# A change to a kernel

A Trainium2 kernel in raw Bass. Each change is traced through the code before it is run; then its result is given, and at the end why.

## The kernel

This version passes the check below. Parts that the changes do not touch are left out, as marked.

~~~python
from contextlib import ExitStack
import concourse.bass as bass
from concourse import mybir
F32 = mybir.dt.float32
F32R = mybir.dt.float32r
ALU = mybir.AluOpType
ACT = mybir.ActivationFunctionType
AX_X = mybir.AxisListType.X
P = 128
HEADS = 16
GROUP = 4
# ... lines 12 to 21 stand in the diff
    HD = D // HEADS
    KC = D // P
    NT = B
    NG = NT // GROUP
    N = GROUP * L
    SQ = 4
    R = N // 8
    HV = HD + 1
    assert L == P and D == KC * P and HD == 16 and HEADS == 16 and NT % GROUP == 0 and R == 64
    STEPS = NT + LAG["ffn"]
    with ExitStack() as es:
        def sb(name, shape, dt=F32):
            return es.enter_context(nc.sbuf_tensor(name, shape, dt))
        def ps(name):
            return es.enter_context(nc.psum_tensor(name, [P, 512], F32))
        def sem(name):
            return es.enter_context(nc.semaphore(name))
# ... lines 39 to 45 stand in the diff
        x1_t = sb("x1_t", [P, 2, 2, KC * L], F32R)
        nat = sb("nat", [P, 6, N])
        q_z = sb("q_z", [P, 2, 2, HEADS, R])
        k_z = sb("k_z", [P, 2, GROUP, HEADS, R])
        v_z = sb("v_z", [P, 2, GROUP, HV, R])
        shifted = sb("shifted", [P, 2, 256])
        probs_t = sb("probs_t", [P, 2, 16, 2, HEADS])
        row_max = sb("row_max", [P, 16])
        recip = sb("recip", [P, 16])
        attn = sb("attn", [P, 256])
        attn_t = sb("attn_t", [P, 2, HEADS, R])
        attn_in = sb("attn_in", [P, 2, KC, N])
        stats = sb("stats", [P, 4, 6])
        mv = sb("mv", [P, 4, 2])
        ln_c = sb("ln_c", [P, 4, 3])
        neg_half = sb("neg_half", [P, 1])
        ident = sb("ident", [P, P])
        ones_f = sb("ones_f", [P, P])
        in_class = sb("in_class", [P, 8])
        is_low = sb("is_low", [P, 1])
        half_bias = sb("half_bias", [P, 2])
        wq_t = sb("wq_t", [P, 2, KC, D], F32R)
        wk_t = sb("wk_t", [P, 2, KC, D], F32R)
        wv_t = sb("wv_t", [P, 2, KC, D], F32R)
        wo_t = sb("wo_t", [P, KC * D])
        wf_t = sb("wf_t", [P, KC * D], F32R)
        bo_row = sb("bo_row", [P, D])
        bo_gated = sb("bo_gated", [P, D])
        bias_col = sb("bias_col", [P, 3 * KC])
        gates = sb("gates", [P, 2])
        gates_t = sb("gates_t", [P, 2])
        scal = sb("scal", [P, 8])
        p_tr = ps("p_tr")
        p_proj = [ps("p_proj0"), ps("p_proj1")]
        p_score = ps("p_score")
        p_tx = ps("p_tx")
        p_value = ps("p_value")
        p_out = ps("p_out")
        p_ffn = ps("p_ffn")
        p_turn, p_x1t = p_tx[:, 0:256], p_tx[:, 256:512]
        w_loaded = sems("w_loaded", 5)
# ... lines 87 to 93 stand in the diff
        k_stacked = sems("k_stacked", 2)
        v_stacked = sems("v_stacked", 2)
# ... lines 96 to 102 stand in the diff
        wo_ordered = sem("wo_ordered")
        w_transposed = sem("w_transposed")
        w_hi = sem("w_hi")
        abs_summed = sem("abs_summed")
        abs_total = sem("abs_total")
        setup_chain = sem("setup_chain")
        w_ready = sem("w_ready")
        gates_tanh = sem("gates_tanh")
        bo_ready = sem("bo_ready")
        stats1 = sem("stats1")
        mv1 = sem("mv1")
        stats2 = sem("stats2")
        mv2 = sem("mv2")
        ln1_chain = sem("ln1_chain")
        ln2_chain = sem("ln2_chain")
        xn_ready = sem("xn_ready")
        x1n_ready = sem("x1n_ready")
        bias_added = sem("bias_added")
        xc_turned = sem("xc_turned")
        xc_hi = sem("xc_hi")
        xc_lo = sem("xc_lo")
# ... lines 124 to 129 left out
        exp_done = sem("exp_done")
# ... lines 131 to 134 left out
        out_done = sem("out_done")
        x1_ready = sem("x1_ready")
        x1_turned = sem("x1_turned")
        x1_hi = sem("x1_hi")
        x1_lo = sem("x1_lo")
        ffn_done = sem("ffn_done")
        y_ready = sem("y_ready")
        weights = [wq, wk, wv, wo, wf]
        w_raw = [attn_t[:, i // 2, 8 * (i % 2):8 * (i % 2) + 8, :].rearrange("p i r -> p (i r)").rearrange(
# ... lines 144 to 151 stand in the diff
            if dram is attn_dram:
                return dram[g:g + 1, :, :].rearrange("a p m -> (a p m)")
            n = NT // 2 // NG
            return dram[n * g:n * g + n, :, :, :].rearrange("a m p r -> (a m p r)")
        def chunk_rows(dram, g, c):
            return scratch(dram, g).rearrange("(k c p r) -> c p k r", k=8, c=KC, r=R)[c, :, :, :]
        def class_rows(dram, g, first, n):
            return scratch(dram, g).rearrange("(n f) -> n f", n=P)[first:first + n, :]
        def at(s, stage):
            n = s - LAG[stage]
            return n if 0 <= n < NT else None
        def begun(s, stage):
            return max(0, min(NT, s - LAG[stage] + 1))
        block = es.enter_context(nc.Block())
        @block.sync
        def _(sp):
            def load_x(t):
                if t >= 8:
                    sp.wait_ge(xn_ready, t - 7)
                if t >= SLOTS:
# ... lines 172 to 180 stand in the diff
                for i, b in enumerate((bq, bk, bv)):
                    for c in range(KC):
                        if i < 2:
                            col = b.rearrange("(i c d a) -> c d i a", c=KC, i=HEADS, a=1)[c, :, :, :]
                        else:
                            col = b[c * P:c * P + P].rearrange("(p a) -> p a", a=1)
                        sp.dma_start(bias_col[:, KC * i + c:KC * i + c + 1], col,
                                     allow_slow_non_contiguous=True).then_inc(bias_loaded, 16)
            def load_gates():
                sp.dma_start(bo_row[:, :], bo.rearrange("(a d) -> a d", a=1).to_broadcast([P, D])
                             ).then_inc(gates_loaded, 16)
                for i, g in enumerate((g_xattn, g_ffn)):
                    sp.dma_start(gates[:, i:i + 1],
                                 g.rearrange("(a d) -> a d", a=1).to_broadcast([P, 1])).then_inc(gates_loaded, 16)
            def read_q(g):
                sp.wait_ge(nat_written[0], 32 * (g + 1))
                if g >= 2:
                    sp.wait_ge(scored, GROUP * (g - 1))
                else:
                    sp.wait_ge(q_zeroed, g + 1)
                for a in range(2):
                    sp.dma_start(q_z[64 * a:64 * a + 64, g % 2, a, :, :].rearrange("p i r -> p (i r)"),
                                 class_rows(q_dram, g, 64 * a, 64)).then_inc(q_stacked[g % 2], 16)
            def read_k(g):
                sp.wait_ge(nat_written[1], 32 * (g + 1))
# ... lines 206 to 212 stand in the diff
                        sp.dma_start(k_z[h:h + 16, g % 2, b, :, :].rearrange("p i r -> p (i r)"),
                                     class_rows(k_dram, g, h, 16)).then_inc(k_stacked[g % 2], 16)
            def read_v(g):
                sp.wait_ge(nat_written[2], 32 * (g + 1))
                if g >= 2:
                    sp.wait_ge(value_done, GROUP * (g - 1))
                else:
                    sp.wait_ge(v_zeroed, 6 * (g + 1))
                for b in range(GROUP):
                    sp.dma_start(v_z[32 * b:32 * b + 32, g % 2, b, 0:HD, :].rearrange("p d r -> p (d r)"),
                                 class_rows(v_dram, g, 32 * b, 32)).then_inc(v_stacked[g % 2], 16)
            def write_attn(g):
                sp.wait_ge(attn_turned, GROUP * (g + 1))
                sp.dma_start(attn_dram[g, :, :], attn_t[:, g % 2, :, :].rearrange("p i r -> p (i r)")
                             ).then_inc(attn_written, 16)
            def read_attn(g):
                sp.wait_ge(attn_written, 16 * (g + 1))
                if g >= 2:
                    sp.wait_ge(out_done, GROUP * (g - 1))
                for c in range(KC):
                    sp.dma_start(attn_in[:, g % 2, c, :].rearrange("p (k r) -> p k r", r=R),
                                 chunk_rows(attn_dram, g, c)).then_inc(attn_loaded[g % 2], 16)
            def store(f):
# ... lines 236 to 261 stand in the diff
            load_weight(0)
            load_x(1)
            load_x(2)
            load_c(2)
            load_x(3)
            load_c(3)
            load_biases()
            for s in range(STEPS + 1):
                step(s)
            for i in range(4):
                sp.wait_ge(y_stored[i], 16 * (NT // 4))
        @block.gpsimd
        def _(pool):
            pool.memset(ident[:, :], 0.0).then_inc(const_ready, 1)
# ... lines 276 to 278 left out
            pool.affine_select(out=ident[:, :], in_=ident[:, :], compare_op=ALU.not_equal, fill=1.0, base=0,
# ... lines 280 to 286 left out
            def layer_norm(chain, src, dst, slot, t):
                c = ln_c[:, slot, :]
                nc.gpsimd.tensor_scalar(c[:, 0:1], mv[:, slot, 1:2], LN_EPS, None, ALU.add).then_inc(chain, 1)
# ... lines 290 to 292 left out
                nc.gpsimd.tensor_scalar(c[:, 2:3], mv[:, slot, 0:1], c[:, 1:2], -1.0, ALU.mult, ALU.mult
                                        ).then_inc(chain, 1)
                pool.wait_ge(chain, 3 * t + 3)
                return nc.gpsimd.tensor_scalar(dst, src, c[:, 1:2], c[:, 2:3], ALU.mult, ALU.add)
            def add_bias(o):
                if o == 0:
                    pool.wait_ge(bo_ready, 1)
                pool.wait_ge(xn_ready, o + 1)
                nc.gpsimd.tensor_tensor(x_all[:, o % SLOTS, :], x_all[:, o % SLOTS, :], bo_gated[:, :], ALU.add
                                        ).then_inc(bias_added, 1)
            def step(s):
                t = at(s, "ln1")
                if t is not None:
                    pool.wait_ge(mv1, t + 1)
                    pool.wait_ge(x_loaded[t % 8], 16 * (t // 8 + 1))
                    if t >= 2:
                        pool.wait_ge(xc_turned, t - 1)
                    layer_norm(ln1_chain, x_all[:, t % SLOTS, :], xn[:, t % 2, :], t % 2, t).then_inc(xn_ready, 1)
                o = at(s, "out")
                if o is not None:
                    pool.wait_ge(mv2, o + 1)
                    pool.wait_ge(x1_ready, o + 1)
                    if o >= 2:
                        pool.wait_ge(x1_turned, o - 1)
                    layer_norm(ln2_chain, x_all[:, o % SLOTS, :], x1n[:, o % 2, :], 2 + o % 2, o).then_inc(x1n_ready, 1)
                o = s + 2 - LAG["out"]
# ... lines 319 to 325 stand in the diff
        def _(act):
            def load_c(t):
                act.dma_start(c_in[:, t, :], ctx[t, :, :]).then_inc(c_loaded[t], 16)
            def load_weight(i):
                act.dma_start(w_raw[i], weights[i].rearrange("(c p) d -> p c d", p=P)).then_inc(w_loaded[i], 16)
# ... lines 331 to 337 stand in the diff
                src = w_bank[i][:, :]
                to = w[:, 0, :, :].rearrange("p c d -> p (c d)")
                if i < 2:
                    src = head_minor(src)
                    to = to.rearrange("p (c d i) -> p c d i", c=KC, i=HEADS)
                act.activation(to, src, ACT.Copy, scale=scale).then_inc(w_hi, 1)
            def weights_of():
                act.wait_ge(w_transposed, 4)
                act.activation(wo_t[:, :], w_bank[3][:, :], ACT.Copy).then_inc(w_hi, 1)
                act.wait_ge(gates_loaded, 48)
                act.activation(gates_t[:, :], gates[:, :], ACT.Tanh).then_inc(gates_tanh, 1)
                act.wait_ge(w_loaded[4], 16)
                act.activation(shifted[:, :, :].rearrange("p s q -> p (s q)"),
                               w_raw[4].rearrange("p c d -> p (c d)"), ACT.Abs,
                               accum_out=scal[:, 0:1]).then_inc(abs_summed, 1)
# ... lines 353 to 356 left out
            def keep_chunk(g, c):
                i = 6 * g + c
                act.wait_ge(projected, i + 1)
                if i == 0:
                    act.wait_ge(dve_const, 2)
                    act.wait_ge(bias_loaded, 16 * 3 * KC)
                if g > 0:
                    act.wait_ge(nat_written[c // KC], 32 * g)
                src, to = p_proj[i % 2][:, :], nat[:, c, :]
                if c < 2 * KC:
                    src = src.rearrange("p (q h y) -> p h q y", q=SQ, h=8)
                    to = to.rearrange("p (h q y) -> p h q y", q=SQ, h=8)
                else:
                    src = src.rearrange("p (w h y) -> p h w y", w=8, h=8)
                    to = to.rearrange("p (h w y) -> p h w y", w=8, h=8)
                act.activation(to, src, ACT.Identity, bias=bias_col[:, c:c + 1]).then_inc(nat_ready, 1)
                write_chunk(g, c)
            def step(s):
                t = at(s, "turn")
                if t is not None:
                    g = t // GROUP
                    act.wait_ge(xc_turned, t + 1)
# ... lines 379 to 388 stand in the diff
                    if e == 0:
                        act.wait_ge(dve_const, 4)
                        act.wait_ge(w_ready, 3 * KC + 1)
                    if e >= 2:
                        act.wait_ge(value_done, e - 1)
                    for half in range(2):
# ... lines 395 to 420 stand in the diff
        def _(dve):
            def fill_v(slot, half):
                dve.memset(v_z[:, slot, 2 * half:2 * half + 2, :, :], 0.0).then_inc(v_zeroed, 1)
            def ones_v(slot):
# ... lines 425 to 434 stand in the diff
                        src = src.rearrange("p (i d) -> p d i", i=HEADS)
                        hi, lo = (v.rearrange("p (d i) -> p d i", i=HEADS) for v in (hi, lo))
                    dve.scalar_tensor_tensor(out=lo, in0=src, scalar=scale, in1=hi.bitcast(F32),
                                             op0=ALU.mult, op1=ALU.subtract).then_inc(w_ready, 1)
            def small_constants():
                dve.wait_ge(bias_loaded, 16 * 3 * KC)
                dve.tensor_scalar(bias_col[:, 0:KC], bias_col[:, 0:KC], q_scale, None, ALU.mult).then_inc(dve_const, 1)
                dve.wait_ge(const_ready, 6)
                dve.tensor_reduce(is_low[:, :], in_class[:, :].rearrange("p (b s) -> p s b", s=2)[:, 1:2, :], AX_X,
                                  ALU.add).then_inc(setup_chain, 1)
                dve.wait_ge(setup_chain, 1)
                dve.tensor_scalar(half_bias[:, 0:1], is_low[:, :], MASKED, None, ALU.mult).then_inc(dve_const, 1)
                dve.tensor_scalar(half_bias[:, 1:2], is_low[:, :], -1.0, -MASKED, ALU.add, ALU.mult
                                  ).then_inc(dve_const, 1)
            def order_wo():
                dve.wait_ge(w_loaded[3], 16)
                dve.tensor_copy(wo_raw.rearrange("p c (d i) -> p c d i", i=HEADS),
                                w_raw[3].rearrange("p c (i d) -> p c d i", i=HEADS)).then_inc(wo_ordered, 1)
            def ternary_weights():
                dve.wait_ge(gates_tanh, 1)
# ... lines 455 to 461 stand in the diff
                dve.tensor_scalar(scal[:, 3:4], scal[:, 1:2], -0.5, None, ALU.mult).then_inc(setup_chain, 1)
                dve.tensor_tensor(scal[:, 4:5], scal[:, 1:2], gates_t[:, 1:2], ALU.mult).then_inc(setup_chain, 1)
                dve.wait_ge(setup_chain, 5)
                dve.wait_ge(w_transposed, 5)
                above, below = (probs_t[:, i, :, :, :].rearrange("p k x i -> p (k x i)") for i in range(2))
                dve.tensor_scalar(above, w_bank[4][:, :], scal[:, 2:3], None, ALU.is_gt).then_inc(setup_chain, 1)
                dve.tensor_scalar(below, w_bank[4][:, :], scal[:, 3:4], None, ALU.is_lt).then_inc(setup_chain, 1)
# ... lines 469 to 479 stand in the diff
                    dve.wait_ge(scored, e + 1)
                    dve.tensor_reduce(row_max[:, :], scores, AX_X, ALU.max).then_inc(max_done, 1)
                    dve.wait_ge(max_done, e + 1)
                    if e >= 2:
                        dve.wait_ge(probs_turned, e - 1)
# ... lines 485 to 524 stand in the diff
                    dve.wait_ge(value_done, v + 1)
                    dve.reciprocal(recip[:, :].rearrange("p (k a) -> p k a", a=1), out3[:, :, HD:HV]
                                   ).then_inc(recip_done, 1)
                    dve.wait_ge(recip_done, v + 1)
                    dve.tensor_tensor(attn[:, :].rearrange("p (k d) -> p k d", d=HD), out3[:, :, 0:HD],
                                      recip[:, :].rearrange("p (k a) -> p k a", a=1).to_broadcast([P, 16, HD]),
                                      ALU.mult).then_inc(attn_kept, 1)
                    g = v // GROUP
                    dve.wait_ge(attn_kept, v + 1)
                    if v == 0:
                        dve.wait_ge(w_transposed, 5)
                    if g >= 2:
# ... lines 537 to 556 stand in the diff
            for s in range(STEPS + 1):
                step(s)
        @block.tensor
        def _(pe):
            def turn_weight(i):
                pe.wait_ge(w_loaded[i], 16)
                if i == 3:
                    pe.wait_ge(wo_ordered, 1)
                w = wo_raw if i == 3 else w_raw[i]
                for kc in range(KC):
                    for oc in range(KC):
                        o = kc * D + oc * P
                        last = pe.transpose(w_bank[i][:, o:o + P], w[:, oc, kc * P:kc * P + P], ident[:, :])
                last.then_inc(w_transposed, 1)
            def scores(e):
                g, u = e // GROUP, e % GROUP
                if u == 0:
# ... lines 574 to 580 stand in the diff
                for s2 in range(2):
                    for sl in range(2):
                        for sq in range(SQ):
                            r = 16 * sq + 8 * sl + 4 * s2 + u
                            last = pe.matmul(cols[32 * sq:32 * sq + 32, s2, sl, :, :],
                                             q_z[:, g % 2, :, :, :].rearrange("p a i r -> p (a i) r")[:, :, r],
                                             k_z[:, g % 2, :, :, :].rearrange("p b i r -> p (b i) r")[:, :, r],
                                             start=True, stop=True)
                last.then_inc(scored, 1)
            def turn_probs(s, e):
                pe.wait_ge(shift_done, e + 1)
# ... lines 592 to 600 stand in the diff
            def values(v):
                g, u = v // GROUP, v % GROUP
                if u == 0:
                    pe.wait_ge(v_stacked[g % 2], 16 * GROUP * (g // 2 + 1))
                pe.wait_ge(exp_done, 2 * (v + 1))
# ... lines 606 to 612 stand in the diff
                        for sq in range(SQ):
                            r = 16 * sq + 8 * a + 4 * s2 + u
                            last = pe.matmul(cells[32 * sq:32 * sq + 32, s2, a, :, :],
                                             probs_t[:, v % 2, 8 * s2 + 2 * sq + a, :, :].rearrange("p x i -> p (x i)"),
                                             v_z[:, g % 2, :, :, :].rearrange("p b d r -> p (b d) r")[:, :, r],
                                             start=True, stop=True)
                last.then_inc(value_done, 1)
            PARTS = ((0, 0), (0, 1), (1, 0))
            def project(g, c):
# ... lines 622 to 629 stand in the diff
                    pe.wait_ge(nat_ready, i - 1)
                w, src = ((wq_t, 0), (wk_t, KC), (wv_t, KC))[c // KC]
                o = c % KC * P
                for kc in range(KC):
                    for ws, ms in PARTS:
                        last = pe.matmul(p_proj[i % 2][:, :], w[:, ws, kc, o:o + P], xc_t[:, g % 2, ms, src + kc, :],
                                         start=(kc == 0 and (ws, ms) == PARTS[0]),
                                         stop=(kc == KC - 1 and (ws, ms) == PARTS[-1]))
                last.then_inc(projected, 1)
            def step(s):
# ... lines 640 to 657 stand in the diff
                    if f >= 1:
                        pe.wait_ge(y_ready, f)
                    for kc in range(KC):
                        for part in range(2):
                            last = pe.matmul(p_ffn[:, 0:D], x1_t[:, f % 2, part, kc * L:(kc + 1) * L],
# ... lines 663 to 708 stand in the diff
        "L0_xattn_wv_w", "L0_xattn_wv_b", "L0_xattn_fo_w", "L0_xattn_fo_b", "L0_ffn_weight"]
def kernel(**inputs):
    import concourse.bacc as _bacc
    import numpy as _np
    from concourse.bass_utils import run_bass_kernel_spmd as _run
    nc = _bacc.Bacc("TRN2", target_bir_lowering=False, num_devices=1)
# ... lines 715 to 729 left out
~~~

## The check

Each version is built for the chip and then run in the instruction-level simulator with its race detector on. The run must end, and the outputs must be finite and agree with the reference within bounds. A version can fail by a data race, a semaphore race, a deadlock, NaN or inf, wrong values, a read of memory that it has not written, or a refusal by the build. The simulator fills memory that was never written with NaN and refuses most reads of bytes that still belong to an earlier tile. The race detector takes semaphore waits and drains, with what follows from them, as order. Queue order serves between TensorE's matmuls and transposes, except in the row-tile case below; on another engine it does not order a compute instruction's write after an earlier compute instruction's read, whatever the distance. It also counts as data races, when nothing orders them, two engines on one PSUM bank and 32-partition quadrant, reads included; two matmuls from different row tiles of one tiling mode into one bank and quadrant; and two Pool instructions in which different Q7 cores both read or both write the same 16 partitions, the cores being counted from each operand's start partition. A wait on an engine's compute instruction covers its earlier compute instructions. Most reads of SBUF or PSUM bytes last written under another tensor's name are refused, padding included.

## Change 1, to the kernel above

~~~diff
--- before.py
+++ after.py
@@ -12,10 +12,11 @@
 MASKED = -1e30
 LN_EPS = 1e-5
 TERNARY_EPS = 1e-5
-LAG = dict(ln1=0, turn=1, project=5, score=9, value=10, out=15, x1t=16, ffn=17)
-CHUNKS = ((0, 1), (2,), (3, 4), (5,))
+LAG = dict(ln1=0, turn=1, project=5, score=13, value=14, out=19, x1t=20, ffn=20)
+CHUNKS = ((0, 1), (2, 3), (4,), (5,))
 AHEAD = 4
-SLOTS = 24
+C_AHEAD = 2
+SLOTS = 26
 def gated_block(nc, x, ctx, g_xattn, g_ffn, wq, bq, wk, bk, wv, bv, wo, bo, wf, out, q_dram, k_dram, v_dram,
                 attn_dram):
     B, L, D = x.shape
@@ -39,7 +40,7 @@
         def sems(name, n):
             return [sem(f"{name}{i}") for i in range(n)]
         x_all = sb("x_all", [P, SLOTS, D])
-        c_in = sb("c_in", [P, 6, D])
+        c_in = sb("c_in", [P, 4, D])
         xn = sb("xn", [P, 2, D])
         x1n = sb("x1n", [P, 2, D])
         xc_t = sb("xc_t", [P, 2, 2, 2 * KC, N], F32R)
@@ -87,7 +88,7 @@
         bias_loaded = sem("bias_loaded")
         gates_loaded = sem("gates_loaded")
         x_loaded = sems("x_loaded", 8)
-        c_loaded = sems("c_loaded", 6)
+        c_loaded = sems("c_loaded", 4)
         y_stored = sems("y_stored", 4)
         nat_written = [sem("q_written"), sem("k_written"), sem("v_written")]
         q_stacked = sems("q_stacked", 2)
@@ -96,7 +97,7 @@
         attn_written = sem("attn_written")
         attn_loaded = sems("attn_loaded", 2)
         q_zeroed = sem("q_zeroed")
-        k_zeroed = sem("k_zeroed")
+        k_zeroed = sems("k_zeroed", 2)
         v_zeroed = sem("v_zeroed")
         const_ready = sem("const_ready")
         dve_const = sem("dve_const")
@@ -144,8 +145,10 @@
             "p (c d) -> p c d", c=KC) for i in range(4)]
         w_raw.append(attn_in[:, 0, 0, :].rearrange("p (c d) -> p c d", c=KC))
         wo_raw = attn_in[:, 0, 1, :].rearrange("p (c d) -> p c d", c=KC)
-        w_bank = [p_proj[0], p_proj[1], p_score, p_value, p_ffn]
+        w_bank = [p_value, p_out, p_ffn, p_tx, p_value]
         q_scale = float(HD) ** -0.5
+        def tr_bank(t):
+            return p_score if t in (1, 3) else p_tr
         def head_minor(w):
             return w.rearrange("p (c i d) -> p c d i", c=KC, i=HEADS)
         def scratch(dram, g):
@@ -172,9 +175,9 @@
                     sp.wait_ge(y_stored[t % 4], 16 * ((t - SLOTS) // 4 + 1))
                 sp.dma_start(x_all[:, t % SLOTS, :], x[t, :, :]).then_inc(x_loaded[t % 8], 16)
             def load_c(t):
-                if t >= 6:
-                    sp.wait_ge(xc_turned, t - 5)
-                sp.dma_start(c_in[:, t % 6, :], ctx[t, :, :]).then_inc(c_loaded[t % 6], 16)
+                if t >= 4:
+                    sp.wait_ge(xc_turned, t - 3)
+                sp.dma_start(c_in[:, t % 4, :], ctx[t, :, :]).then_inc(c_loaded[t % 4], 16)
             def load_weight(i):
                 sp.dma_start(w_raw[i], weights[i].rearrange("(c p) d -> p c d", p=P)).then_inc(w_loaded[i], 16)
             def load_biases():
@@ -206,7 +209,7 @@
                 if g >= 2:
                     sp.wait_ge(scored, GROUP * (g - 1))
                 else:
-                    sp.wait_ge(k_zeroed, 2 * (g + 1))
+                    sp.wait_ge(k_zeroed[g], 2)
                 for b in range(GROUP):
                     for a in range(2):
                         h = 64 * a + 16 * b
@@ -236,26 +239,26 @@
                 sp.wait_ge(y_ready, f + 1)
                 sp.dma_start(out[f, :, :], x_all[:, f % SLOTS, :]).then_inc(y_stored[f % 4], 16)
             def step(s):
-                n = s - LAG["project"]
                 a = s - LAG["value"]
-                if n >= GROUP and n % GROUP == 0 and n // GROUP <= NG:
-                    read_v(n // GROUP - 1)
                 if a >= GROUP and a % GROUP == 0 and a // GROUP <= NG:
                     read_attn(a // GROUP - 1)
                 if AHEAD <= s + AHEAD < NT:
                     load_x(s + AHEAD)
-                    load_c(s + AHEAD)
-                if s == 0:
+                if AHEAD <= s + C_AHEAD < NT:
+                    load_c(s + C_AHEAD)
+                if s == 1:
                     load_gates()
                     load_weight(3)
                     load_weight(4)
                 f = at(s - 1, "ffn")
                 if f is not None:
                     store(f)
-                if n >= 0 and n % GROUP == 1 and n // GROUP < NG:
+                n = s - LAG["project"]
+                if n >= 0 and n % GROUP == 3 and n // GROUP < NG:
                     read_q(n // GROUP)
-                if n >= 0 and n % GROUP == 3 and n // GROUP < NG:
                     read_k(n // GROUP)
+                if n >= GROUP and n % GROUP == 0 and n // GROUP <= NG:
+                    read_v(n // GROUP - 1)
                 if 0 <= a < NT and a % GROUP == GROUP - 1:
                     write_attn(a // GROUP)
             load_x(0)
@@ -319,7 +322,11 @@
                 if 0 <= o < NT:
                     add_bias(o)
                 if s == LAG["project"] + 1:
+                    pool.memset(k_z[:, 0, 2:4, :, :], 0.0).then_inc(k_zeroed[0], 1)
+                if s == LAG["project"] + 3:
                     pool.memset(q_z[:, 1, :, :, :], 0.0).then_inc(q_zeroed, 1)
+                if s == LAG["project"] + 5:
+                    pool.memset(k_z[:, 1, 0:2, :, :], 0.0).then_inc(k_zeroed[1], 1)
             for s in range(STEPS):
                 step(s)
         @block.scalar
@@ -331,7 +338,7 @@
             def fill_k(slot, half):
                 act.activation(k_z[:, slot, 2 * half:2 * half + 2, :, :].rearrange("p b i r -> p (b i r)"),
                                ones_f[:, 0:1].to_broadcast([P, 2 * HEADS * R]), ACT.Copy, scale=0.0
-                               ).then_inc(k_zeroed, 1)
+                               ).then_inc(k_zeroed[slot], 1)
             def weight_hi(i):
                 w, scale = ((wq_t, q_scale), (wk_t, 1.0), (wv_t, 1.0))[i]
                 act.wait_ge(w_transposed, i + 1)
@@ -379,10 +386,23 @@
                     if g >= 2:
                         act.wait_ge(projected, 6 * (g - 1))
                     o = t % GROUP * L
-                    act.activation(xc_t[:, g % 2, 0, :, o:o + L], p_tr[:, :].rearrange("p (b l) -> p b l", b=2 * KC),
+                    act.activation(xc_t[:, g % 2, 0, :, o:o + L], tr_bank(t)[:, :].rearrange("p (b l) -> p b l", b=2 * KC),
                                    ACT.Copy).then_inc(xc_hi, 1)
-                if 1 <= s <= 3:
-                    weight_hi(s - 1)
+                if s == 1:
+                    weight_hi(0)
+                if s == 4:
+                    weight_hi(1)
+                    weight_hi(2)
+                o = at(s, "x1t")
+                if o is not None:
+                    act.wait_ge(x1_turned, o + 1)
+                    if o >= 2:
+                        act.wait_ge(ffn_done, o - 1)
+                    act.activation(x1_t[:, o % 2, 0, :], p_x1t, ACT.Copy).then_inc(x1_hi, 1)
+                n = at(s, "project")
+                chunks = () if n is None else CHUNKS[n % GROUP]
+                for c in chunks[:1]:
+                    keep_chunk(n // GROUP, c)
                 e = at(s, "score")
                 if e is not None:
                     act.wait_ge(probs_turned, e + 1)
@@ -395,26 +415,18 @@
                         act.activation(probs_t[:, e % 2, :, half, :],
                                        p_turn.rearrange("p (k i) -> p k i", i=HEADS), ACT.Exp,
                                        bias=half_bias[:, half:half + 1]).then_inc(exp_done, 1)
-                n = at(s, "project")
-                for c in () if n is None else CHUNKS[n % GROUP]:
+                for c in chunks[1:]:
                     keep_chunk(n // GROUP, c)
-                o = at(s, "x1t")
-                if o is not None:
-                    act.wait_ge(x1_turned, o + 1)
-                    if o >= 2:
-                        act.wait_ge(ffn_done, o - 1)
-                    act.activation(x1_t[:, o % 2, 0, :], p_x1t, ACT.Copy).then_inc(x1_hi, 1)
-                if s == LAG["project"]:
+                if s == 7:
                     weights_of()
-                if s in (4, 8):
-                    fill_k(1, s // 4 - 1)
+                if s == 11:
+                    fill_k(1, 1)
             load_c(0)
             load_weight(1)
             load_c(1)
             load_weight(2)
             act.wait_ge(dve_const, 1)
             fill_k(0, 0)
-            fill_k(0, 1)
             for s in range(STEPS):
                 step(s)
         @block.vector
@@ -425,10 +437,10 @@
                 dve.wait_ge(v_zeroed, 6 * slot + 2)
                 for b in range(GROUP):
                     dve.memset(v_z[32 * b:32 * b + 32, slot, b, HD, :], 1.0).then_inc(v_zeroed, 1)
-            def weight_lo(i):
+            def weight_lo(i, chunks):
                 w, scale = ((wq_t, q_scale), (wk_t, 1.0), (wv_t, 1.0))[i]
                 dve.wait_ge(w_hi, i + 1)
-                for kc in range(KC):
+                for kc in chunks:
                     src = w_bank[i][:, kc * D:kc * D + D]
                     hi, lo = w[:, 0, kc, :], w[:, 1, kc, :]
                     if i < 2:
@@ -455,7 +467,7 @@
                 dve.wait_ge(gates_loaded, 48)
                 dve.tensor_scalar(bo_gated[:, :], bo_row[:, :], gates_t[:, 0:1], None, ALU.mult).then_inc(bo_ready, 1)
                 dve.wait_ge(abs_total, 1)
-                dve.tensor_scalar(scal[:, 1:2], p_turn[:, 0:1], 1.0 / (D * D), TERNARY_EPS, ALU.mult, ALU.max
+                dve.tensor_scalar(scal[:, 1:2], p_out[:, 0:1], 1.0 / (D * D), TERNARY_EPS, ALU.mult, ALU.max
                                   ).then_inc(setup_chain, 1)
                 dve.wait_ge(setup_chain, 2)
                 dve.tensor_scalar(scal[:, 2:3], scal[:, 1:2], 0.5, None, ALU.mult).then_inc(setup_chain, 1)
@@ -469,11 +481,19 @@
                 dve.wait_ge(setup_chain, 7)
                 dve.tensor_tensor(wf_t[:, :], above, below, ALU.subtract).then_inc(w_ready, 1)
             def step(s):
-                x1 = at(s - 1, "x1t")
-                if x1 is not None:
-                    dve.wait_ge(x1_hi, x1 + 1)
-                    dve.tensor_tensor(x1_t[:, x1 % 2, 1, :], p_x1t, x1_t[:, x1 % 2, 0, :].bitcast(F32),
-                                      ALU.subtract).then_inc(x1_lo, 1)
+                f = at(s - 1, "ffn")
+                if f is not None:
+                    dve.wait_ge(ffn_done, f + 1)
+                    dve.scalar_tensor_tensor(out=x_all[:, f % SLOTS, :], in0=p_ffn[:, 0:D], scalar=scal[:, 4:5],
+                                             in1=x_all[:, f % SLOTS, :], op0=ALU.mult, op1=ALU.add).then_inc(y_ready, 1)
+                t = at(s, "ln1")
+                if t is not None:
+                    dve.wait_ge(x_loaded[t % 8], 16 * (t // 8 + 1))
+                    if t >= 2:
+                        dve.wait_ge(xn_ready, t - 1)
+                    dve.bn_stats(stats[:, t % 2, :], x_all[:, t % SLOTS, :]).then_inc(stats1, 1)
+                    dve.wait_ge(stats1, t + 1)
+                    dve.bn_aggr(mv[:, t % 2, :], stats[:, t % 2, :]).then_inc(mv1, 1)
                 e = at(s, "score")
                 if e is not None:
                     scores = p_score[:, 0:256].rearrange("p (k j) -> p k j", j=HEADS)
@@ -485,40 +505,6 @@
                     dve.tensor_tensor(shifted[:, e % 2, :].rearrange("p (k j) -> p k j", j=HEADS), scores,
                                       row_max[:, :].rearrange("p (k a) -> p k a", a=1).to_broadcast([P, 16, HEADS]),
                                       ALU.subtract).then_inc(shift_done, 1)
-                t = at(s, "ln1")
-                if t is not None:
-                    dve.wait_ge(x_loaded[t % 8], 16 * (t // 8 + 1))
-                    if t >= 2:
-                        dve.wait_ge(xn_ready, t - 1)
-                    dve.bn_stats(stats[:, t % 2, :], x_all[:, t % SLOTS, :]).then_inc(stats1, 1)
-                    dve.wait_ge(stats1, t + 1)
-                    dve.bn_aggr(mv[:, t % 2, :], stats[:, t % 2, :]).then_inc(mv1, 1)
-                t = at(s, "turn")
-                if t is not None:
-                    o = t % GROUP * L
-                    g = t // GROUP
-                    dve.wait_ge(xc_hi, t + 1)
-                    dve.tensor_tensor(xc_t[:, g % 2, 1, :, o:o + L], p_tr[:, :].rearrange("p (b l) -> p b l", b=2 * KC),
-                                      xc_t[:, g % 2, 0, :, o:o + L].bitcast(F32), ALU.subtract).then_inc(xc_lo, 1)
-                f = at(s, "ffn")
-                if f is not None:
-                    dve.wait_ge(ffn_done, f + 1)
-                    dve.wait_ge(x1_ready, f + 1)
-                    dve.scalar_tensor_tensor(out=x_all[:, f % SLOTS, :], in0=p_ffn[:, 0:D], scalar=scal[:, 4:5],
-                                             in1=x_all[:, f % SLOTS, :], op0=ALU.mult, op1=ALU.add).then_inc(y_ready, 1)
-                o = at(s, "out")
-                if o is not None:
-                    dve.wait_ge(out_done, o + 1)
-                    dve.wait_ge(bias_added, o + 1)
-                    dve.scalar_tensor_tensor(out=x_all[:, o % SLOTS, :], in0=p_out[:, 0:D], scalar=gates_t[:, 0:1],
-                                             in1=x_all[:, o % SLOTS, :], op0=ALU.mult, op1=ALU.add).then_inc(x1_ready, 1)
-                if o is not None:
-                    dve.wait_ge(x1_ready, o + 1)
-                    if o >= 2:
-                        dve.wait_ge(x1n_ready, o - 1)
-                    dve.bn_stats(stats[:, 2 + o % 2, :], x_all[:, o % SLOTS, :]).then_inc(stats2, 1)
-                    dve.wait_ge(stats2, o + 1)
-                    dve.bn_aggr(mv[:, 2 + o % 2, :], stats[:, 2 + o % 2, :]).then_inc(mv2, 1)
                 v = at(s, "value")
                 if v is not None:
                     out3 = p_value[:, 0:16 * HV].rearrange("p (k d) -> p k d", d=HV)
@@ -537,20 +523,45 @@
                         dve.wait_ge(attn_written, 16 * (g - 1))
                     to = attn_t[:, g % 2, :, :].rearrange("p i (b l z u) -> p u z b l i", b=GROUP, l=2, z=2)
                     dve.transpose(to[:, v % GROUP, :, :, :, :], attn[:, :]).then_inc(attn_turned, 1)
-                if 1 <= s <= 3:
-                    weight_lo(s - 1)
-                if s == 3:
+                t = at(s, "turn")
+                if t is not None:
+                    o = t % GROUP * L
+                    g = t // GROUP
+                    dve.wait_ge(xc_hi, t + 1)
+                    dve.tensor_tensor(xc_t[:, g % 2, 1, :, o:o + L], tr_bank(t)[:, :].rearrange("p (b l) -> p b l", b=2 * KC),
+                                      xc_t[:, g % 2, 0, :, o:o + L].bitcast(F32), ALU.subtract).then_inc(xc_lo, 1)
+                o = at(s, "x1t")
+                if o is not None:
+                    dve.wait_ge(x1_hi, o + 1)
+                    dve.tensor_tensor(x1_t[:, o % 2, 1, :], p_x1t, x1_t[:, o % 2, 0, :].bitcast(F32),
+                                      ALU.subtract).then_inc(x1_lo, 1)
+                o = at(s, "out")
+                if o is not None:
+                    dve.wait_ge(out_done, o + 1)
+                    dve.wait_ge(bias_added, o + 1)
+                    dve.scalar_tensor_tensor(out=x_all[:, o % SLOTS, :], in0=p_out[:, 0:D], scalar=gates_t[:, 0:1],
+                                             in1=x_all[:, o % SLOTS, :], op0=ALU.mult, op1=ALU.add).then_inc(x1_ready, 1)
+                    dve.wait_ge(x1_ready, o + 1)
+                    if o >= 2:
+                        dve.wait_ge(x1n_ready, o - 1)
+                    dve.bn_stats(stats[:, 2 + o % 2, :], x_all[:, o % SLOTS, :]).then_inc(stats2, 1)
+                    dve.wait_ge(stats2, o + 1)
+                    dve.bn_aggr(mv[:, 2 + o % 2, :], stats[:, 2 + o % 2, :]).then_inc(mv2, 1)
+                if s in (2, 3):
+                    weight_lo(0, (s - 2,))
+                if s == 4:
                     small_constants()
-                if s == 4:
+                if s in (5, 6):
+                    weight_lo(s - 4, range(KC))
+                if s == 6:
                     fill_v(0, 1)
                     ones_v(0)
-                if s == 5:
                     order_wo()
-                if s == 6:
+                if s == 8:
                     ternary_weights()
-                if s in (7, 8):
-                    fill_v(1, s - 7)
-                if s == 8:
+                if s in (9, 10):
+                    fill_v(1, s - 9)
+                if s == 10:
                     ones_v(1)
             dve.memset(ones_f[:, :], 1.0).then_inc(dve_const, 1)
             fill_v(0, 0)
@@ -574,7 +585,7 @@
                     pe.wait_ge(q_stacked[g % 2], 16 * 2 * (g // 2 + 1))
                     pe.wait_ge(k_stacked[g % 2], 16 * 8 * (g // 2 + 1))
                 if e == 0:
-                    pe.wait_ge(w_ready, 3 * KC)
+                    pe.wait_ge(xc_lo, 4)
                 else:
                     pe.wait_ge(shift_done, e)
                 cols = p_score[:, 0:256].rearrange("p (z b s j) -> p z s b j", z=2, b=GROUP, s=2)
@@ -592,9 +603,9 @@
                 if e >= 1:
                     pe.wait_ge(exp_done, 2 * e)
                 else:
-                    pe.wait_ge(w_ready, 3 * KC + 1)
-                if begun(s - 1, "x1t") > 0:
-                    pe.wait_ge(x1_lo, begun(s - 1, "x1t"))
+                    pe.wait_ge(w_hi, 4)
+                if begun(s, "x1t") > 0:
+                    pe.wait_ge(x1_lo, begun(s, "x1t"))
                 for s2 in range(2):
                     last = pe.transpose(p_turn[:, P * s2:P * s2 + P], shifted[:, e % 2, P * s2:P * s2 + P], ident[:, :])
                 last.then_inc(probs_turned, 1)
@@ -606,7 +617,7 @@
                 if v >= 1:
                     pe.wait_ge(attn_kept, v)
                 else:
-                    pe.wait_ge(w_hi, 4)
+                    pe.wait_ge(w_ready, 3 * KC + 1)
                 cells = p_value[:, 0:16 * HV].rearrange("p (z b a d) -> p z a b d", z=2, b=GROUP, a=2)
                 for s2 in range(2):
                     for a in range(2):
@@ -622,8 +633,6 @@
                 i = 6 * g + c
                 if g == 0 and c % KC == 0:
                     pe.wait_ge(w_ready, c + KC)
-                if i < 2:
-                    pe.wait_ge(w_ready, 2 * KC)
                 if c == 0:
                     pe.wait_ge(xc_lo, GROUP * (g + 1))
                 if i >= 2:
@@ -640,18 +649,52 @@
                 e = at(s, "score")
                 if e is not None:
                     scores(e)
+                v = at(s, "value")
+                if v is not None:
+                    values(v)
                 t = at(s, "turn")
                 if t is not None:
                     if t == 0:
                         pe.wait_ge(const_ready, 4)
                     pe.wait_ge(xn_ready, t + 1)
-                    pe.wait_ge(c_loaded[t % 6], 16 * (t // 6 + 1))
-                    if t >= 1:
+                    pe.wait_ge(c_loaded[t % 4], 16 * (t // 4 + 1))
+                    if t >= 4:
                         pe.wait_ge(xc_lo, t)
+                    elif t >= 2:
+                        pe.wait_ge(xc_lo, t - 1)
                     for i in range(2 * KC):
-                        src = xn[:, t % 2, i * P:i * P + P] if i < KC else c_in[:, t % 6, (i - KC) * P:(i - KC) * P + P]
-                        last = pe.transpose(p_tr[:, i * L:(i + 1) * L], src, ident[:, :])
+                        src = xn[:, t % 2, i * P:i * P + P] if i < KC else c_in[:, t % 4, (i - KC) * P:(i - KC) * P + P]
+                        last = pe.transpose(tr_bank(t)[:, i * L:(i + 1) * L], src, ident[:, :])
                     last.then_inc(xc_turned, 1)
+                o = at(s, "x1t")
+                if o is not None:
+                    pe.wait_ge(x1n_ready, o + 1)
+                    if o >= 1:
+                        pe.wait_ge(x1_lo, o)
+                    if begun(s - 1, "score") > 0:
+                        pe.wait_ge(exp_done, 2 * begun(s - 1, "score"))
+                    for kc in range(KC):
+                        last = pe.transpose(p_x1t[:, kc * L:(kc + 1) * L], x1n[:, o % 2, kc * P:kc * P + P], ident[:, :])
+                    last.then_inc(x1_turned, 1)
+                o = at(s, "out")
+                if o is not None:
+                    g, q = o // GROUP, o % GROUP
+                    if q == 0:
+                        pe.wait_ge(attn_loaded[g % 2], 16 * KC * (g // 2 + 1))
+                    if o >= 1:
+                        pe.wait_ge(x1_ready, o)
+                    for kc in range(KC):
+                        last = pe.matmul(p_out[:, 0:D], attn_in[:, g % 2, kc, q * P:q * P + P],
+                                         wo_t[:, kc * D:(kc + 1) * D], start=(kc == 0), stop=(kc == KC - 1))
+                    last.then_inc(out_done, 1)
+                n = at(s, "project")
+                chunks = () if n is None else CHUNKS[n % GROUP]
+                for c in chunks[:1]:
+                    project(n // GROUP, c)
+                if e is not None:
+                    turn_probs(s, e)
+                for c in chunks[1:]:
+                    project(n // GROUP, c)
                 f = at(s, "ffn")
                 if f is not None:
                     pe.wait_ge(x1_lo, f + 1)
@@ -663,46 +706,20 @@
                                              wf_t[:, kc * D:(kc + 1) * D], start=(kc + part == 0),
                                              stop=(kc == KC - 1 and part == 1))
                     last.then_inc(ffn_done, 1)
-                o = at(s, "out")
-                if o is not None:
-                    g, b = o // GROUP, o % GROUP
-                    if b == 0:
-                        pe.wait_ge(attn_loaded[g % 2], 16 * KC * (g // 2 + 1))
-                    if o >= 1:
-                        pe.wait_ge(x1_ready, o)
-                    for kc in range(KC):
-                        last = pe.matmul(p_out[:, 0:D], attn_in[:, g % 2, kc, b * P:b * P + P], wo_t[:, kc * D:(kc + 1) * D],
-                                         start=(kc == 0), stop=(kc == KC - 1))
-                    last.then_inc(out_done, 1)
-                n = at(s, "project")
-                chunks = () if n is None else CHUNKS[n % GROUP]
-                for c in chunks[:1]:
-                    project(n // GROUP, c)
-                if e is not None:
-                    turn_probs(s, e)
-                v = at(s, "value")
-                if v is not None:
-                    values(v)
-                for c in chunks[1:]:
-                    project(n // GROUP, c)
-                o = at(s, "x1t")
-                if o is not None:
-                    pe.wait_ge(x1n_ready, o + 1)
-                    if o >= 1:
-                        pe.wait_ge(x1_lo, o)
-                    pe.wait_ge(exp_done, 2 * begun(s, "score"))
-                    for kc in range(KC):
-                        last = pe.transpose(p_x1t[:, kc * L:(kc + 1) * L], x1n[:, o % 2, kc * P:kc * P + P], ident[:, :])
-                    last.then_inc(x1_turned, 1)
-                if 1 <= s <= 3:
-                    turn_weight(s - 1)
-                if s == LAG["project"]:
+                if s == 1:
+                    turn_weight(0)
+                if s == 4:
+                    turn_weight(1)
+                    turn_weight(2)
+                if s == 7:
+                    pe.wait_ge(w_ready, 2)
                     turn_weight(3)
                     turn_weight(4)
-                if s == LAG["project"] + 1:
+                if s == 8:
                     pe.wait_ge(abs_summed, 1)
                     pe.wait_ge(dve_const, 1)
-                    pe.matmul(p_turn[:, 0:1], ones_f[:, :], scal[:, 0:1], start=True, stop=True).then_inc(abs_total, 1)
+                    pe.wait_ge(w_ready, 2 * KC)
+                    pe.matmul(p_out[:, 0:1], ones_f[:, :], scal[:, 0:1], start=True, stop=True).then_inc(abs_total, 1)
             for s in range(STEPS):
                 step(s)
 _INS = ["x", "ctx_1024", "g_xattn", "g_ffn", "L0_xattn_wq_w", "L0_xattn_wq_b", "L0_xattn_wk_w", "L0_xattn_wk_b",
~~~

### Trace

1. The hunks in order.
- LAG, CHUNKS, C_AHEAD, SLOTS: score 13, value 14, out 19, x1t 20, ffn 20; `SLOTS` 24 to 26.
- `c_in` 6 to 4 slots; `c_loaded` 6 to 4.
- `k_zeroed` becomes two semaphores.
- `w_bank` becomes `[p_value, p_out, p_ffn, p_tx, p_value]`; `tr_bank(t)` gives p_score for t of 1 or 3, else p_tr.
- SP: `load_c` on modulus 4; `read_k` waits `k_zeroed[g]`; the step is reordered, with `load_x(s + AHEAD)` still before `store(f)`.
- Pool: memsets of k_z slot 0 halves 2:4 at s=6 and slot 1 halves 0:2 at s=10; the q_z slot 1 memset moves to s=8.
- ACT: new setup times, x1t before exp.
- DVE: reordered, ffn at s-1, x1t at s, weight_lo split, `p_out` holds the abs total.
- PE: values, turn, x1t, out, project, turn_probs, ffn; new waits on the setup banks.

2. Space. `x_all` gains 2 x 256 x 4 = 2048 bytes per partition and `c_in` loses 2 x 1024 = 2048 (with D = 256, from HD == 16 and HEADS == 16). The net is zero.

3. Transpose banks. Can t=2 overwrite p_tr too soon? It waits `xc_lo, t - 1` = 1, which is tile 0's last reader; that DVE read itself followed `xc_hi` 1. t=3 waits 2 and covers tile 1 in p_score. t=4 waits 4. `scores(0)` waits `xc_lo, 4`, so p_score is free of tile 3. These close.

4. `c_in`. `load_c(4)` at s=2 waits `xc_turned, 1`, which is tile 0, the holder of slot 0. A later trip, t=20, waits 17, which is tile 16. PE's count for t=4 is `16 * (4 // 4 + 1)` = 32 on c_loaded[0]. Tiles 0 and 1 come from ACT's queue, 2 and 3 from SP. Each semaphore's next load follows the turn of its previous tile. This closes.

5. k_z zeroing. Slot 0: `fill_k(0, 0)` on ACT gives one and the Pool memset at s=6 gives one; `read_k(0)` at n=3, s=8 waits for 2, the whole total. Slot 1: Pool at s=10 and ACT at s=11; `read_k(1)` at n=7, s=12 waits for 2. A total of two leaves no other mix of increments. Both Pool writes start at partition 0, so the Q7 cores keep the same partitions.

6. Weight banks. p_value: PE writes at s=1, ACT reads (`w_hi` 1), DVE reads at s=2 and 3 (`w_ready` 1, 2). `turn_weight(4)` rewrites p_value after `pe.wait_ge(w_ready, 2)`. p_out: DVE finishes at s=5 with w_ready 4, and the ones matmul waits `w_ready, 2 * KC` = 4. p_ffn is read at s=6, w_ready 6. Projection chunks 0, 2 and 4 wait 2, 4 and 6; they run at s=5, 6 and 7, so the producers lie earlier or in the same step without a cycle. `values(0)` waits 7, after both threshold reads of p_value. `turn_probs` for e=0 waits `w_hi, 4`, ACT's read of p_tx. These close.

7. p_tx, shared by p_turn and p_x1t. PE at s=20 waits `exp_done, 2 * begun(19, "score")` = 14 before writing p_x1t, and `turn_probs` then waits `x1_lo, begun(20, "x1t")` = 1. ACT does x1_hi before exp, and DVE reaches x1_lo after shift_done of the same step. PE has already issued scores and values, which DVE needs first. There is neither a bank clash nor a cycle. Then ffn 0 needs x1_lo 1, ready in that step.

8. DVE lost `dve.wait_ge(x1_ready, f + 1)` in ffn. x1_ready f+1 is waited on by DVE itself in the out block one step before, so its own write is ordered. Pool's read of the x_all slot for x1n is before x1n_ready, x1_turned, x1_hi, x1_lo and ffn_done. This closes.

9. V and attention. `read_v(0)` at s=9 waits v_zeroed 6 (two fills, four ones by s=6); `read_v(1)` at s=13 waits 12 (s=10). `write_attn(0)` is at a=3, s=17, `read_attn(0)` at s=18, out 0 at s=19. This closes.

10. `x_all` reuse. The printed lines are `if t >= SLOTS:` and `sp.wait_ge(y_stored[t % 4], 16 * ((t - SLOTS) // 4 + 1))`. The store is `.then_inc(y_stored[f % 4], 16)`. Is t % 4 still the semaphore of tile t - SLOTS? With 24 slots, t=24 reuses tile 0, and 24 % 4 = 0 agrees. With 26, t=26 reuses tile 0, whose store increments y_stored[0], but the wait is on y_stored[2] for 16 * (0 // 4 + 1) = 16. Only store(2) gives y_stored[2] its first 16.

11. Is store(2) issued before that wait? SP runs `load_x(s + AHEAD)` before `store(f)` in its step, with f = at(s - 1, "ffn") = s - 21. Step 21: load_x(25) has no y_stored wait, then store(0). Step 22: load_x(26) waits y_stored[2] >= 16. Store(1) stands later in step 22 and store(2) in step 23. Both are behind the wait on the same SP program. ACT issues no output store in the printed parts; `store` belongs to SP. The wait cannot be met, whatever the other engines do.

12. Does t=26 occur? The guard is `AHEAD <= s + AHEAD < NT`. The value of NT is not printed. NT is a multiple of 4, so any NT from 28 up meets it. The ring of 24 slots with a wait for reuse, widened to 26 as the lags grow, points to such an NT, but an NT of 24 or less would leave the branch dead.

13. What follows the stop: tile 26 is never loaded, DVE's ln1 at s=26 waits on x_loaded[2] for ever, and the other engines starve behind it. A possible race, load_x taking a slot on the wrong store's completion, would need the wait to pass, and it never does at t=26.

14. Weighing. Setup banks, p_tx sharing, k_z counts and c_in close. The mismatch between `t % 4` and a ring of 26 is certain on every schedule once NT is 28 or more: SP waits at step 22 for a store it would issue at step 23. The forecast is a deadlock, with the only doubt on the unprinted NT.

Verdict before the run: it deadlocks (chance of passing: 4 in 100).

### Result

The version deadlocked.

~~~text
DeadlockException: Deadlock detected!
simulate(): machine quiescent with 7 timeline(s) still parked — deadlock:
  Core 0: SP waits for an instruction of its own.
  Core 0: SP is stuck at I-244 (DMACopy, kernel.py:176): y_stored2 (Sem121) is 0 and must be >= 16. SP I-255 (DMACopy, kernel.py:240) would add 16, but comes 6 instructions after this wait, on the same engine; 7 more instructions would add to it.
  Core 0: PE is stuck at I-3763 (EventSemaphore, just before kernel.py:667): c_loaded0 (Sem115) is 96 and must be >= 112. SP I-246 (DMACopy, kernel.py:180) would add 16, but comes 1 instruction after I-244, where SP is stuck; 1 more instruction would add to it.
  Core 0: PL is stuck at I-809 (EventSemaphore, just before kernel.py:292): mv2 (Sem153) is 6 and must be >= 7. DVE I-2186 (BNStatsAggregate, kernel.py:549) would add 1, but comes 6 instructions after I-2176, where DVE is stuck; 25 more instructions would add to it.
  Core 0: ACT is stuck at I-1468 (EventSemaphore, just before kernel.py:389): xc_turned (Sem159) is 24 and must be >= 25. PE I-3767 (Matmult, kernel.py:667) would add 1, but comes 4 instructions after I-3763, where PE is stuck; 7 more instructions would add to it.
  Core 0: DVE is stuck at I-2176 (TensorTensor, kernel.py:531): xc_hi (Sem160) is 24 and must be >= 25. ACT I-1469 (Activation, kernel.py:389) would add 1, but comes 1 instruction after I-1468, where ACT is stuck; 7 more instructions would add to it.
~~~

## Trying a fix

Steps 10 and 11 found it: SP's I-244 is `load_x(26)`, waiting for `y_stored2` at 16 while I-255, `store(2)`, comes 6 instructions later. `SLOTS = 26` broke `t % 4`; the semaphore index must come from `t - SLOTS`, as the count does. The 26 slots can stay.

~~~diff
--- before.py
+++ after.py
@@ -173,5 +173,5 @@
                     sp.wait_ge(xn_ready, t - 7)
                 if t >= SLOTS:
-                    sp.wait_ge(y_stored[t % 4], 16 * ((t - SLOTS) // 4 + 1))
+                    sp.wait_ge(y_stored[(t - SLOTS) % 4], 16 * ((t - SLOTS) // 4 + 1))
                 sp.dma_start(x_all[:, t % SLOTS, :], x[t, :, :]).then_inc(x_loaded[t % 8], 16)
             def load_c(t):
~~~

`load_x(t)` runs at step t - 4 and now waits for `store(t - 26)`, issued at step t - 5. The next store on that semaphore, `store(t - 22)`, follows the wait on SP, so the count is exact and race-free. `load_c(24)` then follows and frees PE. No space or total changes. The remaining risk is a fault in the steps after 22 or a value error, neither reached by the stopped run; the group waits appear to close. Chance of passing: 90 in 100.

The patched version passed the check.

The pass confirms that the patch cures the fault: `load_x` waits for the store that frees its slot, and the run ends with right values (not run on a chip). The 26 slots and the new lags stay, nothing is given up, and no other place needs mending. The forecast's "neither reached by the stopped run" is too wide: SP stopped at s=22, but DVE was already at s=25.

## Why change 1 failed

A wait on a store's semaphore for a ring slot, as in `x_all`, is meant to cover the store of the slot's previous holder, and must not need an increment that the waiting engine itself issues only later. Here the previous holder's store increments `y_stored[(t - SLOTS) % 4]`. With 24 slots, a multiple of 4, that index equalled `t % 4`, which protected the old line.

A chip would hang too (not run): the code makes the wait unsatisfiable, and the Trainium skill's page on debugging hangs lists unsatisfiable semaphore waits as a cause.

The trace in hindsight. The forecast before the first run was right. Steps 10 and 11 decided it. Step 8 is false in "in the out block one step before": DVE does out f in step f + 19 and ffn f in step f + 21, two steps before; its closure still holds. Step 13 is false in "DVE's ln1 at s=26 waits on x_loaded[2] for ever": DVE stops at s=25 on `xc_hi` 25, because load_c(24) is also behind SP's wait and PE stops on `c_loaded0`. Step 12 inferred NT, which is unprinted. The message settles it: I-255 plus 7 more increments make 8 stores on `y_stored2`, so NT is 32. The patched version passed with that one index changed, which bears out the closures of the other steps for these inputs.

To carry over. When a ring's slot count changes, recompute for the first reuse which rotating semaphore the previous holder's store increments, and, where the waiting engine also issues that store, check that the store comes before the wait; `t % 4` equals `(t - SLOTS) % 4` only while `SLOTS` is a multiple of 4.
